# A change to a kernel

A Trainium2 kernel in raw Bass. Each change is traced through the code before it is run; then its result is given, and at the end why.

## The inputs

The reference program's inputs, by name, type and shape:

~~~text
L0_attn_hidden_states: float32 [8, 256, 256]
L0_attn_Wq: float32 [256, 256]
L0_attn_Wk: float32 [64, 256]
L0_attn_Wv: float32 [64, 256]
L0_attn_Wo: float32 [256, 256]
L0_ffn_gate_w: float32 [16, 256]
L0_ffn_expert_bias: float32 [16]
L0_ffn_w1: float32 [16, 256, 176]
L0_ffn_w2: float32 [16, 176, 256]
L0_ffn_w3: float32 [16, 256, 176]
L0_ffn_sw1: float32 [256, 352]
L0_ffn_sw2: float32 [352, 256]
L0_ffn_sw3: float32 [256, 352]
L0_c: float32 [8, 256]
L0_wmod: float32 [256, 1536]
~~~

## The kernel

This version passes the check below. Parts that the changes do not touch are left out, as marked.

~~~python
from contextlib import ExitStack
import math
import numpy as np
import concourse.bass as bass
from concourse import mybir
ALU = mybir.AluOpType
ACT = mybir.ActivationFunctionType
AX = mybir.AxisListType
F32 = mybir.dt.float32
F32R = mybir.dt.float32r
BF16 = mybir.dt.bfloat16
U32 = mybir.dt.uint32
I32 = mybir.dt.int32
P = 128
B, S, HID = 8, 256, 256
QT = S // P
NT = B * QT
KC = HID // P
H, KV, D = 8, 2, 32
REP = H // KV
# ... lines 21 to 29 left out
E, INTER, TOPK, G, TOPK_G = 16, 176, 4, 4, 2
# ... lines 31 to 34 left out
HB = INTER - HA
HW = INTER + HB
FAR = 1e30
W13, W2A, W2B = KC * 2 * INTER, HID, HID
# ... lines 39 to 43 left out
ROW = HID + 2 * E
CAP = P + NT * P
TILES = TOPK * NT + E
SLOT_ROWS = E * CAP
# ... lines 48 to 50 left out
PLACE_OF = {n: STAGED.get(n, -1 - n % 2) for n in range(NE)}
# ... lines 52 to 57 left out
K1, K0, SC = 128, 192, 320
PC = 384
def constants():
    inv = (1.0 / np.float32(THETA) ** (np.arange(0, D, 2, dtype=np.float32) / np.float32(D))).astype(np.float32)
    freqs = np.arange(S, dtype=np.float32)[:, None] * inv[None, :]
    cos, sin = np.cos(freqs).astype(np.float32), np.sin(freqs).astype(np.float32)
    rope = np.stack([np.concatenate([cos, cos], 1), np.concatenate([-sin, sin], 1)], 1)
    rope = rope.reshape(QT, P, 2, D).transpose(1, 2, 0, 3)
    lower = (np.arange(G)[None, :] < np.arange(G)[:, None]).astype(np.float32)
    key, col = np.arange(P)[:, None], np.arange(SC)[None, :]
    key, query = np.where(col < K1, key + P, key), np.where(col < K1, col + P, col - K1)
    allowed = (key <= query) & (key > query - WINDOW)
    p = np.arange(P)
    wide = lambda x: np.ascontiguousarray(np.broadcast_to(np.asarray(x, np.float32).reshape(1, -1), (P, np.size(x))))
    fill = P * np.arange(E)
    fill[0] = -1
    return {
        "mask": np.where(allowed, 0.0, -1e5).astype(np.float32),
        "rope": np.ascontiguousarray(rope),
        "ident": np.eye(P, dtype=np.float32),
        "before": (p[:, None] < p[None, :]).astype(np.float32),
        "small": np.concatenate([
            wide(lower),
            wide(np.arange(E)),
            wide(CAP * np.arange(E) + P),
            wide(fill),
            (TOPK * (np.arange(NT)[None, :] * P + p[:, None])).astype(np.float32),
            (TOPK * NT * P + np.arange(TILES)[None, :] * P + p[:, None]).astype(np.float32),
            p[:, None].astype(np.float32),
            (p[:, None] - P).astype(np.float32),
            (P * p[:, None]).astype(np.float32),
        ], 1),
    }
SMALL = {}
for _name, _n in (("lower", G * G), ("iota", E), ("base", E), ("fill", E), ("tok", NT), ("spare", TILES), ("row", 1), ("behind", 1), ("rows", 1)):
    SMALL[_name] = slice(sum(x.stop - x.start for x in SMALL.values()), sum(x.stop - x.start for x in SMALL.values()) + _n)
SMALL_N = sum(x.stop - x.start for x in SMALL.values())
# ... lines 95 to 102 stand in the diff
TABLES = "edge upto count filled tiles origin upto_end end past origin mine own_row own_e cols*2 tables*3 pad masks"
WORKED = {}
_total = 1
for _m in range(len(GROUPS) + 1):
    for _step in (ROUTE1 + " " + ROUTE2 if _m <= LAST else TABLES).split():
        _name, _, _times = _step.partition("*")
        for _ in range(GROUPS[_m][1] if _times == "N" else int(_times or 1)):
            _total += 1
            WORKED[_name, 1 + sum(1 for _k in WORKED if _k[0] == _name and _k[2] == _m), _m] = _total
def build(nc, a, out):
    with ExitStack() as whole:
        def sb(name, shape, dt=F32, ctx=whole):
            return ctx.enter_context(nc.sbuf_tensor(name, shape, dt))
        def sem(name):
            return whole.enter_context(nc.semaphore(name))
        mod_rows = nc.dram_tensor("mod_rows", [B, 4, HID], F32, kind="Internal").ap()
        x1d = nc.dram_tensor("x1d", [NT, P, HID], F32, kind="Internal").ap()
        rows_d = nc.dram_tensor("rows_d", [SLOT_ROWS, ROW], F32, kind="Internal").ap()
        y_d = nc.dram_tensor("y_d", [Y_ROWS, HID], F32, kind="Internal").ap()
        hrow = sb("hrow", [P, NT, ROW])
        gate_t = hrow[:, :, HID:HID + E]
        ident = sb("ident", [P, P])
        slots = sb("slots", [P, NT, TOPK], U32)
        raw = sb("raw", [P, 2, RAW])
        shared = sb("w_shared", [P, SHARED, WE], F32R)
        t = named({
            "row": sb("tab_row", [1, TILES], I32),
            "expert": sb("tab_expert", [1, TILES], I32),
            "spare": sb("tab_spare", [P, TILES], I32),
        })
        r = named({
            "small": sb("small", [P, SMALL_N]), "bias": sb("bias", [P, E]), "before": sb("before", [P, P], BF16),
            "ones": sb("ones", [P, P], BF16), "cum": sb("cum", [P, NT + 1, E], BF16), "slots": slots,
            "worked": sem("r_worked"), "small_in": sem("r_small_in"), "before_set": sem("r_before_set"), "ones_set": sem("r_ones_set"),
            "counted": sem("r_counted"), "placed": sem("r_placed"), "sent": [sem(f"r_sent{b}") for b in range(B)],
# ... lines 138 to 147 left out
        attention(nc, a, mod_rows, x1d, rows_d, hrow, gate_t, ident, w, r)
        sb("w_rest", [P, E - EARLY + SHARED, WE])
        experts(nc, a, out, mod_rows, x1d, rows_d, y_d, hrow, gate_t, t, w, r, ident)
# ... lines 151 to 160 left out
def load_raw(sp, a, w, n):
    if BEFORE[n] is not None:
# ... lines 163 to 180 left out
def attention(nc, a, mod_rows, x1d, rows_d, hrow, gate_t, ident, w, r):
    with ExitStack() as ctx:
        def sb(name, shape, dt=F32):
            return ctx.enter_context(nc.sbuf_tensor(name, shape, dt))
        def sem(name):
            return ctx.enter_context(nc.semaphore(name))
# ... lines 187 to 198 left out
        mask_f = sb("mask_f", [P, SC])
        mask = sb("mask", [P, SC], BF16)
# ... lines 201 to 222 left out
        kn = sb("kn", [P, QT, KV, REP, D])
# ... lines 224 to 226 left out
        capped = sb("capped", [P, REP, SC])
        probs = sb("probs", [P, 2, REP, PC])
        assert 2 * REP * PC == KC * 6 * HID
        wmod = probs[:].rearrange("p g r c -> p (g r c)").rearrange("p (c n) -> p c n", c=KC)
        rden = sb("rden", [P, QT, REP])
# ... lines 232 to 239 left out
        gated, _, scaled2, h2t = (late[:, j] for j in range(4))
# ... lines 241 to 248 left out
        sc_ps = ctx.enter_context(nc.psum_tensor("sc_ps", [P, REP, 512], F32))
        tp = ctx.enter_context(nc.psum_tensor("tp", [P, KC, S], F32))
        qkv_ps = ctx.enter_context(nc.psum_tensor("qkv_ps", [P, QT, 512], F32))
        pv = ctx.enter_context(nc.psum_tensor("pv", [P, 512], F32))
        s = named({n: sem(n) for n in (
# ... lines 254 to 257 left out
            "tanh_done mask_set probs_done pv_mm rden_done attn_done attn_t oth_done otl_done wo_mm gated_done x1_done "
# ... lines 259 to 262 left out
        def steps(step):
            for b in range(-2, B + 1):
                step(b, ahead=b + 2 < B, lead=0 <= b + 1 < B, here=0 <= b < B, lag=0 <= b - 1 < B)
        @block.sync
        def _(sp):
# ... lines 268 to 280 left out
            sp.dma_start(ident[:], a["ident"]).then_inc(s.w_in, 16)
            sp.dma_start(wqkv[:], a["wqkv"]).then_inc(s.w_in, 16)
            sp.dma_start(rope[:], a["rope"]).then_inc(s.w_in, 16)
            sp.dma_start(mask_f[:], a["mask"]).then_inc(s.w_in, 16)
# ... lines 285 to 309 left out
            for e in range(E):
                sp.dma_start(rows_d[e * CAP:e * CAP + P], zeros[:]).then_inc(s.heads_zeroed, 16)
# ... lines 312 to 316 left out
        def _(pool):
# ... lines 318 to 323 left out
                pool.wait_ge(s.var_eps, b + 1)
                pool.tensor_tensor(rstd[:], veps[:], minus_half[:, 0:QT], ALU.pow).then_inc(s.rstd_done, 1)
                after(pool, s.xhat_t, b)
                pool.wait_ge(s.rstd_done, b + 1)
                for t in range(QT):
                    pool.tensor_scalar(xhat[:, t], x1[:, b * 2 + t], mv[:, t, 0:1], rstd[:, t:t + 1], ALU.subtract, ALU.mult).then_inc(s.xhat_done, 1)
            def rotate_sin(b):
                pool.wait_ge(s.qkv_done, b + 1)
                after(pool, s.rot_done, b)
                half = D // 2
                for t in range(QT):
                    src = qkv[:, b % 2, t, 0:(H + KV) * D].rearrange("p (g d) -> p g d", d=D)
                    dst = rsin[:, t].rearrange("p (g d) -> p g d", d=D)
                    for lo, frm in ((0, half), (half, 0)):
                        tab = rope[:, 1, t, lo:lo + half].unsqueeze(1).to_broadcast([P, H + KV, half])
                        pool.tensor_tensor(dst[:, :, lo:lo + half], src[:, :, frm:frm + half], tab, ALU.mult).then_inc(s.rsin_done, 1)
            def group_rstd(b):
                pool.wait_ge(s.rn_eps, b + 1)
                rows = [x[:].rearrange("p (t g) -> p t g", g=NG) for x in (rn, meansq, minus_half)]
                for groups in (slice(H, H + KV), slice(0, H), slice(H + KV, NG)):
                    to, base, power = (x[:, :, groups] for x in rows)
                    pool.tensor_tensor(to, base, power, ALU.pow).then_inc(s.rn_done, 1)
            def normed_v(b, p):
                after(pool, s.pv_mm, 2 * b - 2)
                pool.wait_ge(s.rn_done, (b + 1) * 3)
                for t in range(QT):
                    pool.tensor_tensor(
                        v[:, p, t, :, 0:D], qkv[:, p, t, (H + KV) * D:].rearrange("p (g d) -> p g d", d=D),
                        rn[:, t * NG + H + KV:(t + 1) * NG].unsqueeze(2).to_broadcast([P, KV, D]), ALU.mult).then_inc(s.v_done, 1)
            def step(b, ahead, lead, here, lag):
                if b == -2:
                    pool.wait_ge(s.pool_consts, 3)
                    first_rstd(0)
                    pool.wait_ge(s.w_in, 64)
# ... lines 358 to 370 stand in the diff
                    first_rstd(b + 3)
                if b == -2:
# ... lines 373 to 380 stand in the diff
            act.wait_ge(s.c_in, 16)
            act.activation(ct_tanh[:], ct[:], ACT.Tanh, scale=0.5).then_inc(s.ct_tanh_done, 1)
            act.wait_ge(s.w_in, 64)
            act.activation(wqkvh[:], wqkv[:], ACT.Copy).then_inc(s.wqkvh_done, 1)
            act.wait_ge(s.cols_done, 2)
            def modulated(b):
                act.wait_ge(s.xhat_t, b + 1)
                after(act, s.htl_done, b)
                after(act, s.qkv_mm, b)
                for c in range(KC):
                    scale, shift = (mod_cols[:, 2 * r + c, bass.ds(b, 1)] for r in (1, 0))
                    act.activation(ht[:, c], tp[:, c], ACT.Identity, scale=scale, bias=shift).then_inc(s.ht_done, 1)
                    act.activation(hth[:, c], tp[:, c], ACT.Identity, scale=scale, bias=shift).then_inc(s.hth_done, 1)
            def copy_qkv(b):
                act.wait_ge(s.qkv_mm, b + 1)
                after(act, s.q_done, b - 1)
                after(act, s.k_done, (b - 1) * QT * KV)
                after(act, s.v_done, (b - 1) * QT)
                act.activation(qkv[:, b % 2], qkv_ps[:, :, 0:QKV], ACT.Copy).then_inc(s.qkv_done, 1)
            def square(b):
                act.wait_ge(s.centered, b + 1)
                after(act, s.sumsq_done, b)
                act.activation(squares[:], qkv[:, b % 2], ACT.Square).then_inc(s.squared, 1)
            def normed_k(b):
                act.wait_ge(s.zeros_set, 1)
                after(act, s.k_t, b)
                act.wait_ge(s.rn_done, b * 3 + 1)
                for t in range(QT):
                    for c in range(KV):
                        act.activation(kn[:, t, c], qkv[:, b % 2, t, (H + c) * D:(H + c + 1) * D].unsqueeze(1).to_broadcast([P, REP, D]),
                                       ACT.Identity, scale=rn[:, t * NG + H + c:t * NG + H + c + 1], bias=zeros[:, 0:1]).then_inc(s.k_done, 1)
            def copy_qkt(b, p):
                after(act, s.scores_mm, 2 * b - 2)
                act.wait_ge(s.k_t, b + 1)
                act.activation(kt[:, p].rearrange("p g q -> p (g q)"), qkv_ps[:, 0, :], ACT.Copy).then_inc(s.kt_done, 1)
# ... lines 416 to 422 left out
            def cap(b, g):
# ... lines 424 to 426 left out
                act.activation(capped[:], sc_ps[:, :, 0:SC], ACT.Tanh, scale=SCORE_TO_TANH).then_inc(s.tanh_done, 1)
            def exps(b, g):
# ... lines 429 to 433 left out
                act.activation(probs[:, g, :, 0:SC], capped[:], ACT.Exp, scale=SOFTCAP).then_inc(s.probs_done, 1)
            def step(b, ahead, lead, here, lag):
                if ahead:
                    modulated(b + 2)
                if b == -2:
                    act.activation(mask[:], mask_f[:], ACT.Copy).then_inc(s.mask_set, 1)
                    act.activation(ident_b[:], ident[:], ACT.Copy).then_inc(s.mask_set, 1)
# ... lines 441 to 446 left out
                if here:
                    cap(b, 0)
                if lag:
                    act.wait_ge(s.attn_t, b)
                    after(act, s.wo_mm, b - 1)
                    act.activation(oth[:], tp[:], ACT.Copy).then_inc(s.oth_done, 1)
                if here:
                    exps(b, 0)
                if lead:
                    square(b + 1)
                for n in SPLIT_IN.get(b, ()):
                    split_high(act, w, n)
                if b == -1:
                    act.wait_ge(s.rows_mm, 1)
                    act.activation(rows.rearrange("b r h -> b (r h)")[:, 0:512], sc_ps[0:B, 0, :], ACT.Copy).then_inc(s.rows_copied, 1)
                    act.activation(rows.rearrange("b r h -> b (r h)")[:, 512:1024], sc_ps[0:B, 1, :], ACT.Copy).then_inc(s.rows_copied, 1)
                if here:
                    cap(b, 1)
                    exps(b, 1)
                if lead:
# ... lines 467 to 469 left out
                if lead:
# ... lines 471 to 478 left out
                if b in CHOSEN and b < B:
                    copy_counted(CHOSEN[b])
            steps(step)
        @block.vector
        def _(dve):
# ... lines 484 to 539 left out
            def normalise(b, g):
                n = b * 2 + g
                dve.wait_ge(s.pv_mm, n + 1)
                o = pv[:, 0:QT * REP * (D + 1)].rearrange("p (t h d) -> p t h d", t=QT, h=REP)
# ... lines 544 to 548 left out
                dve.tensor_tensor(attn[:, :, g * REP * D:(g + 1) * REP * D].rearrange("p t (h d) -> p t h d", d=D), o[:, :, :, 0:D],
                                  rden[:].unsqueeze(3).to_broadcast([P, QT, REP, D]), ALU.mult).then_inc(s.attn_done, 1)
            def residual(b, p):
                dve.wait_ge(s.wo_mm, b + 1)
                dve.wait_ge(mod_in[p], 8 * (b - p) + 16)
                dve.tensor_tensor(gated, qkv_ps[:, 1].rearrange("p (t h) -> p t h", t=QT), mod[:, p, 0:1].to_broadcast([P, QT, HID]), ALU.mult)\
# ... lines 555 to 575 left out
            def modulate(b, p):
                dve.wait_ge(s.rstd2_done, b + 1)
                for t in range(QT):
                    dve.wait_ge(s.scaled2_done, b * QT + t + 1)
                    dve.scalar_tensor_tensor(out=hrow[:, b * QT + t, 0:HID], in0=scaled2[:, t], scalar=rstd2[:, t:t + 1], in1=mod[:, p, 1],
# ... lines 581 to 586 left out
            def step(b, ahead, lead, here, lag):
# ... lines 588 to 592 left out
                if b - 1 in CHOSEN:
                    dve.wait_ge(r.placed, CHOSEN[b - 1] + 1)
                    place_rows(dve, r, g, placed, CHOSEN[b - 1])
                if b == B:
                    dve.wait_ge(s.gate_done, b - 1)
                    choose(dve, r, g, hrow, CHOSEN[b])
                if lead:
                    rotate_cos(b + 1)
                if lead:
                    centre(b + 1)
                if b in CHOSEN and b < B:
                    dve.wait_ge(s.gate_done, b - 1)
                    choose(dve, r, g, hrow, CHOSEN[b])
                if lag:
                    dve.wait_ge(s.oth_done, b)
                    after(dve, s.wo_mm, b - 1)
                    dve.tensor_tensor(otl[:], tp[:], oth[:].bitcast(F32), ALU.subtract).then_inc(s.otl_done, 1)
                if b > -2 and ahead:
                    split_h(b + 2)
                if lead:
# ... lines 613 to 621 left out
                    dve.tensor_scalar(rows_sign, gates, 0.0, None, ALU.is_ge).then_inc(s.rows_sign_done, 1)
                    dve.wait_ge(s.rows_neg_done, 1)
                    dve.tensor_tensor(rows_neg, rows_neg, gates, ALU.max).then_inc(s.rows_neg_done, 1)
                    dve.wait_ge(s.rows_sign_done, 1)
                    dve.tensor_scalar(rows_sign, rows_sign, 2.0, -1.0, ALU.mult, ALU.add).then_inc(s.rows_sign_done, 1)
                    dve.wait_ge(s.rows_neg_done, 2)
                    dve.wait_ge(s.rows_sign_done, 2)
                    dve.scalar_tensor_tensor(out=gates, in0=rows_neg, scalar=0.25, in1=rows_sign, op0=ALU.max, op1=ALU.mult).then_inc(s.rows_done, 1)
                    dve.wait_ge(s.woh_done, 1)
                    dve.tensor_tensor(wol[:], wo[:], woh[:].bitcast(F32), ALU.subtract).then_inc(s.wol_done, 1)
                if here:
                    normalise(b, 0)
                if b + 3 < B:
                    layernorm1_stats(b + 3)
                if lead:
                    normed_q(b + 1)
                if lag:
                    normed2(b - 1, (b - 1) % 2)
                    modulate(b - 1, (b - 1) % 2)
                for n in SPLIT_IN.get(b, ()):
                    split_low(dve, w, n)
                    split_low_b(dve, w, n)
                if here:
                    normalise(b, 1)
                if b == B:
                    dve.wait_ge(r.placed, LAST)
                    place_rows(dve, r, g, placed, LAST - 1)
            steps(step)
        @block.tensor
        def _(pe):
            pe.wait_ge(s.ct_silu_done, 1)
            pe.wait_ge(s.wmod_in, 16)
            for m in range(4):
                for k in range(KC):
# ... lines 656 to 661 stand in the diff
                    pe.matmul(out_ap, xh[k], wh[k], start=(k == 0), stop=False)
                    pe.matmul(out_ap, xh[k], wl[k], start=False, stop=False)
                    mm = pe.matmul(out_ap, xl[k], wh[k], start=False, stop=(k == n - 1))
                return mm
            def turn_xhat(b):
                pe.wait_ge(s.xhat_done, (b + 1) * QT)
                if b == 0:
                    pe.wait_ge(s.w_in, 64)
                if b == 1:
                    pe.wait_ge(s.ht_done, KC)
                    pe.wait_ge(s.hth_done, KC)
                after(pe, s.qt_done, b - 1)
                after(pe, s.h2t_done, b - 3)
                for t in range(QT):
                    for c in range(KC):
# ... lines 677 to 682 stand in the diff
                    pe.wait_ge(s.wqkvl_done, 1)
                after(pe, s.qkv_done, b)
                after(pe, s.kt_done, b - 1)
                after(pe, s.gated_done, b - 2)
                for t in range(QT):
                    mm = split3(qkv_ps[:, t, 0:QKV], [hth[:, c, t * P:(t + 1) * P] for c in range(KC)], [htl[:, c, t * P:(t + 1) * P] for c in range(KC)],
# ... lines 689 to 694 stand in the diff
                    for c in range(KV):
                        mm = pe.transpose(qkv_ps[:, 0, c * S + t * P:c * S + (t + 1) * P], kn[:, t, c].rearrange("p r d -> p (r d)"), ident[:])
                mm.then_inc(s.k_t, 1)
                pe.wait_ge(s.q_done, b + 1)
                if b + 1 < B:
                    pe.wait_ge(s.ht_done, (b + 2) * KC)
                    pe.wait_ge(s.hth_done, (b + 2) * KC)
                after(pe, s.oth_done, b - 1)
                after(pe, s.otl_done, b - 1)
                for t in range(QT):
                    for c in range(KV):
                        mm = pe.transpose(tp[:, c, t * P:(t + 1) * P], qn[:, t, c * P:(c + 1) * P], ident[:])
                mm.then_inc(s.q_t, 1)
            def scores(b, p, g):
                n = b * 2 + g
                if g == 0:
                    pe.wait_ge(s.qt_done, b + 1)
                    pe.wait_ge(s.kt_done, b + 1)
                if isinstance(b, int) and n == 0:
                    pe.wait_ge(s.rows_copied, 2)
                else:
                    pe.wait_ge(s.tanh_done, n)
                pe.wait_ge(s.mask_set, 2)
                for j in range(REP):
                    pe.matmul(sc_ps[:, j, 0:SC], ident_b[:], mask[:], start=True, stop=False, skip_group_check=True)
                for j in range(REP):
                    r = slice(j * D, (j + 1) * D)
                    pe.matmul(sc_ps[:, j, 0:K1], kt[r, p, g, P:S], qt[r, p, g, P:S], start=False, stop=False, skip_group_check=True, tile_position=(j * D, 0))
                for j in range(REP):
                    r = slice(j * D, (j + 1) * D)
                    mm = pe.matmul(sc_ps[:, j, K1:SC], kt[r, p, g, 0:P], qt[r, p, g, 0:K0], start=False, stop=True, skip_group_check=True, tile_position=(j * D, 0))
                mm.then_inc(s.scores_mm, 1)
            def weigh(b, p, g):
                n = b * 2 + g
                o = pv[:, 0:QT * REP * (D + 1)].rearrange("p (t h d) -> p t h d", t=QT, h=REP)
                pe.wait_ge(s.probs_done, n + 1)
                pe.wait_ge(s.pool_consts, 3)
                pe.wait_ge(s.probs_set, 1)
                if g == 0:
                    pe.wait_ge(s.v_done, (b + 1) * QT)
                    if isinstance(b, int) and b == 0:
                        pe.wait_ge(s.cols_done, 2)
                    after(pe, s.gate_done, b - 1)
                    if b - 1 in CHOSEN:
                        pe.wait_ge(r.placed, CHOSEN[b - 1] + 1)
                else:
                    pe.wait_ge(s.attn_done, n)
                pe.matmul(o[:, 0], masked[:], v[:, p, 1, g].unsqueeze(1).to_broadcast([P, REP, D + 1]), start=True, stop=False, skip_group_check=True)
                for j in range(REP):
                    pe.matmul(o[:, 0, j], probs[:, g, j, P:2 * P], v[:, p, 0, g], start=False, stop=True, skip_group_check=True)
                for j in range(REP):
                    pe.matmul(o[:, 1, j], probs[:, g, j, 2 * P:3 * P], v[:, p, 0, g], start=True, stop=False, skip_group_check=True)
                    mm = pe.matmul(o[:, 1, j], probs[:, g, j, 0:P], v[:, p, 1, g], start=False, stop=True, skip_group_check=True)
                mm.then_inc(s.pv_mm, 1)
            def step(b, ahead, lead, here, lag):
                if ahead:
                    turn_xhat(b + 2)
                if b == B:
# ... lines 753 to 758 stand in the diff
                if lag:
                    pe.wait_ge(s.attn_done, 2 * b)
                    if ahead:
                        pe.wait_ge(s.ht_done, (b + 3) * KC)
                        pe.wait_ge(s.hth_done, (b + 3) * KC)
                    else:
                        pe.wait_ge(s.qt_done, min(b + 1, B))
                        after(pe, s.h2t_done, b - 1)
                    for t in range(QT):
                        for c in range(KC):
                            mm = pe.transpose(tp[:, c, t * P:(t + 1) * P], attn[:, t, c * P:(c + 1) * P], ident[:])
# ... lines 770 to 786 stand in the diff
                if b == -2:
                    for m in range(2):
                        for k in range(KC):
                            mm = pe.matmul(sc_ps[0:B, m], ct_silu[:, k], wmod[:, k, 512 + m * 512:1024 + m * 512], start=(k == 0), stop=(k == KC - 1))
                    mm.then_inc(s.rows_mm, 1)
                if here:
                    weigh(b, b % 2, 1)
# ... lines 794 to 799 stand in the diff
                    else:
                        pe.wait_ge(s.otl_done, b)
                    for t in range(QT):
                        for c in range(KC):
                            mm = pe.transpose(tp[:, c, t * P:(t + 1) * P], hrow[:, (b - 1) * QT + t, c * P:(c + 1) * P], ident[:])
# ... lines 805 to 810 stand in the diff
                    if b in CHOSEN and b < B:
                        count_before(pe, r, g, counted, CHOSEN[b]).then_inc(r.counted, 1)
                    for t in range(QT):
                        for c in range(KC):
                            mm = pe.matmul(pv[:, t * E:(t + 1) * E], h2t[:, c, t * P:(t + 1) * P], wgate[:, c], start=(c == 0), stop=(c == KC - 1))
                    mm.then_inc(s.logits_mm, 1)
            steps(step)
def scratch(alloc, n):
    return named({
        "sig": alloc("sig", [P, n, E], F32), "biased": alloc("biased", [P, n, E], F32), "gmax": alloc("gmax", [P, n, G], F32),
        "g_gt": alloc("g_gt", [P, n, G, G], F32), "g_eq": alloc("g_eq", [P, n, G, G], F32), "rank": alloc("rank", [P, n, G], F32),
        "gfar": alloc("gfar", [P, n, G], F32), "top": alloc("top", [P, n, 8], F32), "idx": alloc("idx", [P, n, 8], U32),
        "idxf": alloc("idxf", [P, n, TOPK], F32), "onehot": alloc("onehot", [P, n, TOPK, E], F32), "picked": alloc("picked", [P, n, E], F32),
        "pick": alloc("pick", [P, n, E], BF16), "wsel": alloc("wsel", [P, n, E], F32), "wsum": alloc("wsum", [P, n], F32),
        "id2": alloc("id2", [P, n, E], F32), "id3": alloc("id3", [P, n, E], F32), "place": alloc("place", [P, n, E], F32),
        "place_k": alloc("place_k", [P, n, TOPK, E], F32), "slot_f": alloc("slot_f", [P, n, TOPK], F32),
    })
def constant(r, name):
    return r.small[:, SMALL[name]]
def choose(dve, r, g, hrow, m):
    at = lambda name, n=1: WORKED[name, n, m]
    c = lambda name: constant(r, name)
    t0, n = GROUPS[m]
    here = slice(t0, t0 + n)
    gate_t = hrow[:, here, HID:HID + E]
    n_gate = [P, n, G, G]
    dve.wait_ge(r.small_in, 48)
    dve.tensor_scalar(g.sig[:, 0:n], gate_t, 0.5, 0.5, ALU.mult, ALU.add).then_inc(r.worked, 1)
    dve.wait_ge(r.worked, at("sig"))
    dve.tensor_tensor(g.biased[:, 0:n], g.sig[:, 0:n], r.bias[:].unsqueeze(1).to_broadcast([P, n, E]), ALU.add).then_inc(r.worked, 1)
    dve.wait_ge(r.worked, at("biased"))
    dve.tensor_reduce(g.gmax[:, 0:n], g.biased[:, 0:n].rearrange("p t (g k) -> p t g k", g=G), AX.X, ALU.max).then_inc(r.worked, 1)
    dve.wait_ge(r.worked, at("gmax"))
    other, own = g.gmax[:, 0:n].unsqueeze(2).to_broadcast(n_gate), g.gmax[:, 0:n].unsqueeze(3).to_broadcast(n_gate)
    dve.tensor_tensor(g.g_gt[:, 0:n], other, own, ALU.is_gt).then_inc(r.worked, 1)
# ... lines 846 to 891 left out
    dve.tensor_tensor(hrow[:, here, HID + E:ROW].bitcast(I32), g.id3[:, 0:n], c("tok")[:, here].unsqueeze(2).to_broadcast([P, n, E]), ALU.add).then_inc(r.worked, 1)
# ... lines 893 to 909 left out
def send_rows(pool, r, rows_d, hrow, t):
    m = max(m for m in range(len(GROUPS)) if GROUPS[m][0] <= t)
    pool.wait_ge(r.worked, WORKED["slots", 1, m])
    for k in range(TOPK):
        pool.indirect_dma_start(rows_d, bass.IndirectOffsetOnAxis(ap=r.slots[:, t, k:k + 1], axis=0), hrow[:, t], None).then_inc(r.sent[t // QT], 16)
def experts(nc, a, out, mod_rows, x1d, rows_d, y_d, hrow, gate_t, tab, w, r, ident):
    with ExitStack() as ctx:
        def sb(name, shape, dt=F32):
            return ctx.enter_context(nc.sbuf_tensor(name, shape, dt))
        def sem(name):
            return ctx.enter_context(nc.semaphore(name))
# ... lines 921 to 924 left out
        silu = sb("silu", [P, 2, INTER])
# ... lines 926 to 929 left out
        to = sb("to", [P, TILES], I32)
# ... lines 931 to 953 left out
        up = ctx.enter_context(nc.psum_tensor("up", [P, 2, 512], F32))
# ... lines 955 to 961 left out
        s = named({n: sem("f_" + n) for n in (
            "xt xh xl up silu hid dup ht hth htl down evac to summed stored added1 added2 gated spread").split()})
# ... lines 964 to 969 left out
        units = [(j, e) for j, (kind, _) in enumerate(jobs) for e in range(SHARED if kind == "shared" else 1)]
# ... lines 971 to 973 left out
        both = [(t, t + FIRST) for t in range(FIRST)]
# ... lines 975 to 988 left out
        def _(sp):
# ... lines 990 to 994 left out
            for i in range(TILES):
# ... lines 996 to 1001 left out
                sp.dma_start(xin[:, i % XR], rows_d[bass.ds(row, P)]).then_inc(x_in[i % XR], 16)
# ... lines 1003 to 1017 left out
        def _(pool):
            split_low(pool, w, EARLY)
            for t in range(12, NT):
                send_rows(pool, r, rows_d, hrow, t)
# ... lines 1022 to 1024 left out
            for i in range(TILES):
                pool.wait_ge(s.evac, FIRST + i + 1)
                pool.wait_ge(s.to, i + 1)
                pool.indirect_dma_start(y_d, bass.IndirectOffsetOnAxis(ap=to[:, i:i + 1], axis=0), yout[:, i % YR], None)\
# ... lines 1029 to 1035 left out
        def _(act):
            def high_x(j):
                act.wait_ge(s.xt, j + 1)
                if j >= XB:
                    act.wait_ge(s.up, last[j - XB] + 1)
                act.activation(xh[:, j % XB], xt_ps[:], ACT.Copy).then_inc(s.xh, 1)
            def gate(u):
                act.wait_ge(s.up, u + 1)
                after(act, s.hid, u - 1)
                act.activation(silu[:, u % 2], up[:, u % 2, 0:INTER], ACT.Silu).then_inc(s.silu, 1)
# ... lines 1046 to 1049 left out
            def evacuate(j):
                kind, t = jobs[j]
                act.wait_ge(s.down, last[j] + 1)
                if kind == "shared":
                    act.wait_ge(r.sent[t // QT], 16 * TOPK * QT)
                    act.activation(hrow[:, t, 0:HID], y_ps[:, j % 2, 0:HID], ACT.Copy).then_inc(s.evac, 1)
# ... lines 1056 to 1059 left out
            def split_high(n):
                act.wait_ge(w.raw_in[PLACE_OF[n]], 16 * TURN[n])
                if GUEST[n] is not None:
# ... lines 1063 to 1078 left out
        def _(dve):
# ... lines 1080 to 1082 left out
            def target(i):
                e = nc.values_load(tab.expert[0:1, i:i + 1], engines=[mybir.EngineType.DVE], min_val=0, max_val=E - 1,
                                   skip_runtime_bounds_check_because="held to E - 1 when worked out")
                ids = xin[:, i % XR, bass.ds(e + (HID + E), 1)].bitcast(I32)
                dve.tensor_tensor(to[:, i:i + 1], ids, tab.spare[:, i:i + 1], ALU.bitwise_or).then_inc(s.to, 1)
                return xin[:, i % XR, bass.ds(e + HID, 1)]
            def hidden(u):
                j, _ = units[u]
# ... lines 1091 to 1096 left out
                for to_cols, cols, done in ((slice(INTER, HW), slice(HA, INTER), s.dup), (slice(0, INTER), slice(0, INTER), s.hid)):
                    y = up[:, u % 2, INTER + cols.start:INTER + cols.stop]
# ... lines 1099 to 1107 left out
            def combine(c):
# ... lines 1109 to 1111 left out
                if t < FIRST:
                    dve.wait_ge(s.evac, FIRST)
                    dve.tensor_tensor(total, total, hrow[:, t, 0:HID], ALU.add).then_inc(s.summed, 1)
# ... lines 1115 to 1126 left out
            def count_tiles():
# ... lines 1128 to 1132 left out
                dve.tensor_tensor(filled[:], count[:].unsqueeze(2).to_broadcast(n_e), c("fill").unsqueeze(1).to_broadcast(n_e), ALU.is_gt).then_inc(r.worked, 1)
# ... lines 1134 to 1151 left out
            def tables():
                dve.wait_ge(s.spread, 1)
                dve.tensor_copy(tab.row[:], spread_ps[0:1, 0]).then_inc(r.worked, 1)
                dve.tensor_copy(tab.expert[:], spread_ps[0:1, 1]).then_inc(r.worked, 1)
                dve.tensor_copy(first_row[:], spread_ps[:, 0]).then_inc(r.worked, 1)
                dve.wait_ge(r.worked, at("tables", 3))
                dve.scalar_tensor_tensor(out=first_row[:], in0=spread_ps[:, 1], scalar=float(CAP), in1=first_row[:], op0=ALU.mult, op1=ALU.subtract).then_inc(r.worked, 1)
                dve.wait_ge(r.worked, at("pad"))
                dve.scalar_tensor_tensor(out=tab.spare[:], in0=first_row[:], scalar=c("behind"), in1=c("spare"), op0=ALU.is_gt, op1=ALU.mult).then_inc(r.worked, 1)
            choose(dve, r, g, hrow, LAST)
            def step(u):
                if starts(u + 2):
                    low_x(units[u + 2][0])
                for n in range(EARLY, NE):
                    if u == HIGH_AT[n] + 1:
                        if n in LOW_DVE:
                            split_low(dve, w, n)
                        split_low_b(dve, w, n)
                if u == -2:
                    dve.wait_ge(r.counted, LAST + 1)
                    place_rows(dve, r, g, counted, LAST)
                if u == -1:
                    count_tiles()
                if 0 <= u < N:
                    hidden(u)
                if u == 0:
                    tables()
                if 0 <= u - 2 < N:
                    low(u - 2)
                if ends(u - 4) and units[u - 4][0] >= FIRST + TILES:
                    c = (units[u - 4][0] - FIRST - TILES) * 2
                    combine(c)
                    combine(c + 1)
            stream(step, 4)
# ... lines 1186 to 1191 stand in the diff
                    held[u] = nc.values_load(tab.expert[0:1, i:i + 1], engines=[mybir.EngineType.PE], min_val=0, max_val=E - 1,
                                             skip_runtime_bounds_check_because="held to E - 1 when worked out")
            def weights(u):
                j, e = units[u]
                kind, i = jobs[j]
                if kind == "shared":
                    return lambda rows, lo, hi: w.shared[0:rows, e, lo:hi]
                return lambda rows, lo, hi: w.routed[0:rows, bass.ds(held[u], 1), lo:hi].rearrange("p o n -> p (o n)")
            def turn_x(j):
                kind, i = jobs[j]
                if kind == "shared":
                    src = hrow[:, i]
                else:
                    pe.wait_ge(x_in[i % XR], 16 * (i // XR) + 16)
                    src = xin[:, i % XR]
                after(pe, s.xl, j)
                for c in range(KC):
                    mm = pe.transpose(xt_ps[:, c], src[:, c * P:(c + 1) * P], ident[:])
                mm.then_inc(s.xt, 1)
            def up_mm(u):
                j, _ = units[u]
                at = weights(u)
                pe.wait_ge(s.xl, j + 1)
                after(pe, s.hid, u - 1)
                if jobs[j][0] == "routed":
                    n = min(jobs[j][1], E - 1) + SHARED + 1
                    if n > EARLY:
                        split_done(pe, w, n - 1)
                        split_done(pe, w, n - 2)
                o = up[:, u % 2, 0:2 * INTER]
                for c in range(KC):
                    wh, wl = at(P, c * 2 * INTER, (c + 1) * 2 * INTER), at(P, O13L + c * 2 * INTER, O13L + (c + 1) * 2 * INTER)
                    pe.matmul(o, xh[:, j % XB, c], wh, start=(c == 0), stop=False)
                    pe.matmul(o, xl[:, j % XB, c], wh, start=False, stop=False)
                    mm = pe.matmul(o, xh[:, j % XB, c], wl, start=False, stop=(c == KC - 1))
                mm.then_inc(s.up, 1)
            def turn(u):
                pe.wait_ge(s.dup, u + 1)
                pe.wait_ge(s.hid, u + 1)
                after(pe, s.htl, u - 1)
                pe.transpose(ht_ps[:, u % 2, 0:P], hid[:, u % HB3, 0:P], ident[:])
                pe.transpose(ht_ps[:, u % 2, P:2 * P], hid[:, u % HB3, HA:HW], ident[:]).then_inc(s.ht, 1)
            def down_mm(u):
                j, e = units[u]
                at = weights(u)
                q = u % 2
                pe.wait_ge(s.htl, u + 1)
                begin, end = first[j] == u, last[j] == u
                if begin and j >= 2:
                    if j - 2 < FIRST + TILES:
                        pe.wait_ge(s.evac, j - 1)
                    else:
                        pe.wait_ge(s.summed, (j - 2 - FIRST - TILES) * 2 + 2)
                o = y_ps[:, j % 2, 0:HID]
                pe.matmul(o, hth[0:HA, q, 0], at(HA, O2A, O2B), start=begin, stop=False)
                pe.matmul(o, htl[0:HA, q, 0], at(HA, O2A, O2B), start=False, stop=False)
                pe.matmul(o, hth[0:HA, q, 0], at(HA, O2AL, WE), start=False, stop=False)
                pe.matmul(o, hth[:, q, 1], at(P, O2B, RAW), start=False, stop=False)
                pe.matmul(o, htl[:, q, 1], at(P, O2B, RAW), start=False, stop=end).then_inc(s.down, 1)
            def step(u):
                if starts(u + 2):
                    turn_x(units[u + 2][0])
# ... lines 1254 to 1263 stand in the diff
                    mm.then_inc(s.spread, 1)
                if 0 <= u + 1 < N:
                    load_expert(u + 1)
                if 0 <= u - 2 < N:
                    turn(u - 2)
                if 0 <= u - 3 < N:
                    down_mm(u - 3)
            stream(step, 3)
def lay_out(i):
    f = {k: np.asarray(x) for k, x in i.items()}
    chunks = lambda w: np.ascontiguousarray(w.reshape(KC, P, -1).transpose(1, 0, 2))
    sh1 = f["L0_ffn_sw1"].reshape(HID, SHARED, INTER).transpose(1, 0, 2)
    sh3 = f["L0_ffn_sw3"].reshape(HID, SHARED, INTER).transpose(1, 0, 2)
    w1 = np.concatenate([sh1, f["L0_ffn_w1"]])
    w3 = np.concatenate([sh3, f["L0_ffn_w3"]])
    w2 = np.concatenate([f["L0_ffn_sw2"].reshape(SHARED, INTER, HID), f["L0_ffn_w2"]])
    w13 = np.concatenate([w1, w3], 2).reshape(NE, KC, P, 2 * INTER).transpose(0, 2, 1, 3).reshape(NE, P, W13)
    w2a = np.concatenate([w2[:, 0:HA], np.zeros((NE, P - HA, HID), np.float32)], 1)
    w2b = np.concatenate([w2[:, HA:], w2[:, HA:]], 1)
    wqkv = np.concatenate([f["L0_attn_Wq"], f["L0_attn_Wk"], f["L0_attn_Wv"]]).T
    return {
        "x": f["L0_attn_hidden_states"],
        "ct": chunks(f["L0_c"].T),
        "wmod": chunks(f["L0_wmod"]),
        "wqkv": chunks(wqkv),
        "wo": chunks(f["L0_attn_Wo"].T),
        "wgate": chunks(f["L0_ffn_gate_w"].T),
        "bias": np.broadcast_to(f["L0_ffn_expert_bias"][None, :], (P, E)),
        "w_raw": np.concatenate([w13, w2a, w2b], 2),
        **constants(),
    }
def kernel(**inputs):
    import concourse.bacc as bacc
    from concourse.bass_utils import run_bass_kernel_spmd
# ... lines 1298 to 1307 left out
~~~

## The check

Each version is built for the chip and then run in the instruction-level simulator with its race detector on. The run must end, and the outputs must be finite and agree with the reference within bounds. A version can fail by a data race, a semaphore race, a deadlock, NaN or inf, wrong values, a read of memory that it has not written, or a refusal by the build. The simulator fills memory that was never written with NaN and refuses most reads of bytes that still belong to an earlier tile.

## Change 1, to the kernel above

~~~diff
--- before.py
+++ after.py
@@ -95,8 +95,9 @@
 GROUPS = [(0, 4), (4, 4), (8, 2), (10, 2), (12, 2), (14, 2)]
 LAST = len(GROUPS) - 1
 SPLIT_IN = {-1: (0, 1), 0: (2, 3), 1: (4, 5), 2: (6,)}
+FILLS_O = {1: 4, 3: 3, 5: 8, 6: 8, 7: 2, 8: 3}
 CHOSEN = {3: 0, 5: 1, 6: 2, 7: 3, 8: 4}
-SENT = {4: (0, 1), 5: (2, 3), 6: (4, 5), 7: (6, 7, 8), 8: (9, 10, 11)}
+SENT = {4: (0, 1), 5: (2,), 6: (3, 4), 7: (5, 6, 7), 8: (8, 9, 10, 11)}
 ROUTE1 = ("sig biased gmax ggt geq geqm ggt rank gfar*2 maskg masked top*N idx*N idxf onehot picked pick cum*N "
           "wsel wsum*2 cw id2 id3 ids")
 ROUTE2 = "place place_k slot_f slots"
@@ -358,13 +359,16 @@
                 if lead:
                     rotate_sin(b + 1)
                 if b in SENT:
-                    for t in SENT[b][:-1]:
+                    for t in SENT[b] if lead else SENT[b][:2]:
                         send_rows(pool, r, rows_d, hrow, t)
                 if lead:
                     group_rstd(b + 1)
                 if lag:
                     pool.wait_ge(s.var2_eps, b)
                     pool.tensor_tensor(rstd2[:], veps2[:], minus_half[:, 0:QT], ALU.pow).then_inc(s.rstd2_done, 1)
+                if b in SENT and not lead:
+                    for t in SENT[b][2:]:
+                        send_rows(pool, r, rows_d, hrow, t)
                 if lead:
                     normed_v(b + 1, (b + 1) % 2)
                 if b + 3 < B:
@@ -373,8 +377,6 @@
                     pool.wait_ge(s.cols_mm, 1)
                     pool.wait_ge(s.rows_mm, 1)
                     pool.memset(probs[:, :, :, SC:PC], MASKED_P).then_inc(s.probs_set, 1)
-                if b in SENT:
-                    send_rows(pool, r, rows_d, hrow, SENT[b][-1])
             steps(step)
         @block.scalar
         def _(act):
@@ -656,6 +658,9 @@
                     mm = pe.matmul(pv[:, m * B:(m + 1) * B], wmod[:, k, m * P:(m + 1) * P], ct_silu[:, k], start=(k == 0), stop=(k == KC - 1))
             mm.then_inc(s.cols_mm, 1)
             counted = pv[:, QT * E:3 * QT * E].rearrange("p (t e) -> p t e", e=E)
+            def fill(n, to=None):
+                for _ in range(n):
+                    pe.matmul(sc_ps[:, REP - 1, SC:512] if to is None else to, ident[:], mask_f[:, 0:512 - SC], start=True, stop=True, skip_group_check=True)
             def split3(out_ap, xh, xl, wh, wl):
                 n = len(xh)
                 for k in range(n):
@@ -677,6 +682,8 @@
                         mm = pe.transpose(tp[:, c, t * P:(t + 1) * P], xhat[:, t, c * P:(c + 1) * P], ident[:])
                 mm.then_inc(s.xhat_t, 1)
             def project(b):
+                if b == 1:
+                    fill(10)
                 pe.wait_ge(s.htl_done, b + 1)
                 pe.wait_ge(s.hth_done, (b + 1) * KC)
                 if b == 0:
@@ -689,6 +696,8 @@
                                 [wqkvh[:, c] for c in range(KC)], [wqkvl[:, c] for c in range(KC)])
                 mm.then_inc(s.qkv_mm, 1)
             def turn_qk(b):
+                if b == 0:
+                    fill(8)
                 pe.wait_ge(s.k_done, (b + 1) * QT * KV)
                 pe.wait_ge(s.qkv_done, min(b + 2, B))
                 for t in range(QT):
@@ -753,6 +762,7 @@
                     pe.wait_ge(s.gate_done, b - 1)
                     pe.wait_ge(s.attn_done, 2 * b)
                     pe.wait_ge(r.placed, LAST - 1)
+                    fill(10)
                     count_before(pe, r, g, counted, LAST - 1).then_inc(r.counted, 1)
                 if here:
                     scores(b, b % 2, 0)
@@ -770,17 +780,20 @@
                     mm.then_inc(s.attn_t, 1)
                 if here:
                     scores(b, b % 2, 1)
+                if here and b in CHOSEN:
+                    weigh(b, b % 2, 0)
                 if lag:
-                    pe.wait_ge(s.otl_done, b)
-                    pe.wait_ge(s.oth_done, b)
                     pe.wait_ge(s.wol_done, 1)
                     pe.wait_ge(s.qkv_done, min(b + 2, B))
                     after(pe, s.gated_done, b - 1)
+                    fill(FILLS_O.get(b, 0), qkv_ps[:, 1, 0:512 - SC])
+                    pe.wait_ge(s.otl_done, b)
+                    pe.wait_ge(s.oth_done, b)
                     for t in range(QT):
                         mm = split3(qkv_ps[:, 1, t * HID:(t + 1) * HID], [oth[:, c, t * P:(t + 1) * P] for c in range(KC)],
                                     [otl[:, c, t * P:(t + 1) * P] for c in range(KC)], [woh[:, c] for c in range(KC)], [wol[:, c] for c in range(KC)])
                     mm.then_inc(s.wo_mm, 1)
-                if here:
+                if here and b not in CHOSEN:
                     weigh(b, b % 2, 0)
                 if ahead:
                     project(b + 2)
@@ -794,6 +807,7 @@
                 if lead:
                     turn_qk(b + 1)
                 if lag:
+                    fill(2 if b < B else 8)
                     pe.wait_ge(s.h2_done, b * QT)
                     if lead:
                         pe.wait_ge(s.qt_done, b + 2)
@@ -805,6 +819,7 @@
                     mm.then_inc(s.h2_t, 1)
                     pe.wait_ge(s.h2t_done, b)
                     if here:
+                        fill(2 if b in CHOSEN else 4)
                         pe.wait_ge(s.attn_done, 2 * b + 2)
                     else:
                         pe.wait_ge(r.placed, LAST)
@@ -1186,6 +1201,9 @@
         @block.tensor
         def _(pe):
             held = {}
+            def fill(n):
+                for _ in range(n):
+                    pe.matmul(up[:, 1, 2 * INTER:2 * INTER + P], ident[:], ident[:], start=True, stop=True, skip_group_check=True)
             def load_expert(u):
                 kind, i = jobs[units[u][0]]
                 if kind == "routed":
@@ -1254,10 +1272,12 @@
                 if 0 <= u < N:
                     up_mm(u)
                 if u == -2:
+                    fill(12)
                     count_before(pe, r, g, counted, LAST)
                     pe.wait_ge(r.worked, WORKED["cum", QT, LAST])
                     pe.matmul(totals, r.ones[:], r.cum[:, NT], start=True, stop=True).then_inc(r.counted, 1)
                 if u == 0:
+                    fill(5)
                     pe.wait_ge(r.worked, WORKED["cols", 2, LAST + 1])
                     for j in range(2):
                         mm = pe.matmul(spread_ps[:, j], cols[0:TILES, j:j + 1].to_broadcast([TILES, P]), ident[0:TILES, 0:TILES], start=True, stop=True)
~~~

### Trace

1. Hunks in order.
- FILLS_O is a new table. SENT is regrouped into the same tokens 0..11.
- Pool step: all sends of a step move before `group_rstd`. When `lead` is false only the first two do, and the rest follow `rstd2`. The trailing send is removed.
- Attention PE: `fill` writes `sc_ps[:, 3, 320:512]` or a given target, reading `ident` and `mask_f`. Calls sit in project(1), turn_qk(0), the start of step 8, twice in the lag part, and before the wo product on `qkv_ps[:, 1, 0:192]`.
- `weigh(b, 0)` moves before wo for b in 3, 5, 6, 7. The `otl_done` and `oth_done` waits move behind the fill.
- Experts PE: `fill` writes `up[:, 1, 352:480]` from `ident`, at u=-2 and u=0.

2. Operands. SC=320, so 512-SC=192. `mask_f` is [P, 320] and 0:192 lies inside it. The output is 192 fp32 columns within one bank. For experts 2*INTER=352, and 352+128=480 is below 512. All operands are F32 in SBUF and the outputs are fp32 PSUM, which is legal for TensorE. With n=0 the loop does nothing.

3. Are `ident` and `mask_f` loaded by the first fill? The first is in project(1), step -1. `turn_xhat(0)` in step -2 has `pe.wait_ge(s.w_in, 64)`, and the four printed loads include both. Later writers of `mask_f` are not printed; the name suggests none.

4. Does a fill break an accumulation group? The Trainium skill's PSUM page says a `first_mm` write clears the bits of the whole bank for the quadrants it touches. Each fill has start=True, so an open group in bank 3 of `sc_ps` would be damaged. The scores groups open and close inside `scores`, and no fill is inside it. The next scores start with the mask product at start=True. The row products of step -2 use banks 0 and 1 and have ended. For wo, the fill precedes `split3`, whose k=0 product starts with start=True on columns 0:256, then 256:512. No sum is lost.

5. Does ACT read bank 3 of `sc_ps` during a fill? Columns are disjoint, but the bank is what collides.
- Step -1: project(1) and turn_qk(0) run before any scores. ACT copies `sc_ps[0:B, 0]` and `[0:B, 1]` only, so bank 3 is idle.
- Step b=1: the lag fill follows `weigh(1, 1)`, which waits `probs_done` 4. That exp reads `capped`, which `cap(1, 1)` writes from `sc_ps`; ACT is a FIFO and cap precedes exps. The exact wait on `tanh_done` in exps is in lines left out, but an exp over `capped` needs it.
- Step 5: the same with `probs_done` 12. The fill after `h2t_done` comes later still.
- Step 8: fill(10) follows `attn_done` 16, which follows `pv_mm` 16, which follows `probs_done` 16. The later fill(8) is also behind it.
- Reads after a fill wait for `scores_mm` of a later matmul, and matmuls complete in program order.

6. Fills into bank 1 of `qkv_ps`. Readers are `copy_qkv` and `residual`; `copy_qkt` reads bank 0. At b=1 the fill follows `qkv_done` 3 (copy of batch 2); project(3) comes later in the step. At b=3 it follows `qkv_done` 5 and `gated_done` 2, so `residual(1)` is done. At b=8 it follows `qkv_done` 8 and `gated_done` 7. The moved `otl_done` and `oth_done` guard `oth` and `otl`, which on TensorE only `split3` reads, and both still precede it. Nothing was lost.

7. Moved `weigh(b, 0)`: data. The pv bank was last read by `normalise(b-1, 1)`, covered by `attn_done` 2b in the lag block printed earlier, and by gate work, covered by `gate_done` b-1. For b=6 and 7, `r.placed` covers the counts at CHOSEN[b-1]; for b=3 and 5, b-1 is not in CHOSEN and step b-1 made no counts. Its inputs wait `probs_done` and `v_done`. `attn` may be overwritten only after pv_mm, and the attn transposes precede weigh in PE order.

8. Moved `weigh(b, 0)`: can it hang at b=5? It needs `probs_done` 11. ACT first does `modulated(7)`, which waits `xhat_t` 8 (issued) and `htl_done` 7 and `qkv_mm` 7 (previous step), then `cap(5, 0)` from scores already issued, then `oth`, which waits `attn_t` 5 (issued) and `wo_mm` 4 (previous step), then the exps. `v_done` 12 comes from Pool step 4. None needs `wo_mm` 5. DVE reaches `otl` before `normalise(5, 0)`, so wo also becomes ready. If residual stands before normalise on DVE, wo still depends on neither. No cycle appears in the printed lines.

9. Pool sends. Step 4 sends 0, 1 (group 0, placed at the start of DVE step 4); the old code already sent 0 at this spot. Step 5 sends 2. Step 6 sends 3, 4; token 4 waits on group 1, as the old code did there. Step 7 sends 5, 6 before rstd2 and 7 after. Step 8 sends 8, 9 (group 2) first, and 10, 11 (group 3) after rstd2, where the old code waited for group 3 before rstd2. So no earlier wait is stricter. Does each token go once? 2+1+2+3+4=12, and experts sends `range(12, NT)`. Every `r.sent[b]` still reaches 16*TOPK*QT. The slots and hrow rows persist, and the `evacuate` write waits on `r.sent`.

10. Experts fills. At u=-2 bank 1 of `up` has no product yet. At u=0 `up_mm(0)` used bank 0, ACT and DVE read bank 0, and `up_mm(1)` comes a step later with its own start=True. Could `counted`, `totals` or `spread_ps` share bank 1? Their declarations are left out. As separately allocated tensors they would not; with a view into `up`, it would matter that fill(5) precedes the `cols` wait. Printed lines give no sign of it.

11. Weighing. No printed line fails. The riskiest new access is the sc_ps bank 3 fill beside ACT's `cap`, closed by `pe.wait_ge(s.probs_done, n + 1)` in `weigh(b, 1)` and by `attn_done` 16 in the last step. What remains is an unseen PSUM alias or an unseen reader, which would give a race. The forecast is that the version passes.

Verdict before the run: it passes the check (chance of passing: 87 in 100).

### Result

The version passed the check. It also gave the right result on a Trainium2 chip.

## Why change 1 passed

A near version failed with a data race:

~~~text
PsumBankConflict: PSUM bank conflict (core 0): Activation READ(sc_ps) and the earlier PE WRITE(sc_ps) both use PSUM bank 3, partitions 0-31, and nothing orders them: the earlier instruction is PE instruction #180 and engine Activation is only synchronized with PE instructions through #176.
Prior Instruction I-2086 :  PE Matmult out=[dt.float32@sc_ps_set+1856:[[2048, 128], [1, 192]]] in=[dt.float32@mask_f_set:[[320, 128], [1, 192]], dt.float32@ident_set:[[128, 128], [1, 128]]] start_tensor_calc=True stop_tensor_calc=True tile_size=(128, 128) tile_position=(0, 0) 
[cut]
~~~

From that version to this one:

~~~diff
--- before.py
+++ after.py
@@ -659,7 +659,7 @@
             mm.then_inc(s.cols_mm, 1)
             counted = pv[:, QT * E:3 * QT * E].rearrange("p (t e) -> p t e", e=E)
-            def fill(n):
+            def fill(n, to=None):
                 for _ in range(n):
-                    pe.matmul(sc_ps[:, REP - 1, SC:512], ident[:], mask_f[:, 0:512 - SC], start=True, stop=True, skip_group_check=True)
+                    pe.matmul(sc_ps[:, REP - 1, SC:512] if to is None else to, ident[:], mask_f[:, 0:512 - SC], start=True, stop=True, skip_group_check=True)
             def split3(out_ap, xh, xl, wh, wl):
                 n = len(xh)
@@ -784,10 +784,10 @@
                     weigh(b, b % 2, 0)
                 if lag:
-                    fill(FILLS_O.get(b, 0))
-                    pe.wait_ge(s.otl_done, b)
-                    pe.wait_ge(s.oth_done, b)
                     pe.wait_ge(s.wol_done, 1)
                     pe.wait_ge(s.qkv_done, min(b + 2, B))
                     after(pe, s.gated_done, b - 1)
+                    fill(FILLS_O.get(b, 0), qkv_ps[:, 1, 0:512 - SC])
+                    pe.wait_ge(s.otl_done, b)
+                    pe.wait_ge(s.oth_done, b)
                     for t in range(QT):
                         mm = split3(qkv_ps[:, 1, t * HID:(t + 1) * HID], [oth[:, c, t * P:(t + 1) * P] for c in range(KC)],
~~~

The easiest place to break is the fill before the output projection. Except at b = 8, which has no scores, it stands after `scores(b, b % 2, 1)` (at b = 3, 5, 6 and 7 with `weigh(b, b % 2, 0)` between), and no wait has shown that ACT's `cap(b, 1)` has read the product in `sc_ps`. A fill into `sc_ps[:, REP - 1, SC:512]` there would share bank 3 with that read. The columns differ (320:512 against 0:320), but the Trainium skill's PSUM page says that disjoint columns of one bank and quadrant still collide.

The near version did this. Its message names the fill (`mask_f`, `ident`, 192 columns) as PE instruction #180, and ACT's read of `sc_ps` in bank 3, with ACT synchronized only through #176. The trip is likely b = 1; the message does not name it.

This version passes `qkv_ps[:, 1, 0:512 - SC]` as the target and puts the fill behind `pe.wait_ge(s.qkv_done, min(b + 2, B))` and `after(pe, s.gated_done, b - 1)`. Those cover the two printed readers of that bank, `copy_qkv` and `residual`. The next write there, `split3`, opens with start=True.

The fills left on bank 3 stand before any scores, or behind `probs_done` of the second group, or behind `attn_done` 16.

The trace in hindsight. The forecast was right. Step 6 decided it: `qkv_done` 3 and 5 and `gated_done` 2 and 7 recount correctly. Step 5 rightly closed the remaining bank 3 fills. Step 11 named the bank 3 fill beside `cap` as the riskiest access, the same hazard as the near version's, but no step said why the projection fill could not use that bank. Step 5 leaned on the wait in `exps`, which is left out, and step 10 on the declarations of `counted`, `totals` and `spread_ps`. The pass settles for the simulator that neither gave a reported conflict, and the chip run gave the right result.

To carry over. When filler matmuls are added to keep TensorE busy, check for each call site which engine may still be reading the target's PSUM bank, whatever the columns, and which wait already passed on TensorE orders that read before the filler.
